# A change to a kernel

A Trainium2 kernel in raw Bass. Each change is traced through the code before it is run; then its result is given, and at the end why.

## The inputs

From the reference program:

~~~python
kernel_name = 'mk_adaln_ffn_d4_seqx_r8_4fa4eb'
~~~

The reference program's inputs, by name, type and shape:

~~~text
x: float32 [64, 32, 512]
cond_128: float32 [64, 128]
fside_S_0: float32 [32]
L0_cond_weight: float32 [32, 8, 9]
L0_cond_c_weight: float32 [32, 128]
L0_ffn_W_org: float32 [512, 512]
L0_ffn_lora_down: float32 [8, 512, 64]
L0_ffn_lora_up: float32 [8, 64, 512]
L0_ffn_lora_keys: float32 [8, 128]
L0_ffn_Wq: float32 [128, 512]
L1_cond_W0: float32 [128, 128]
L1_cond_b0: float32 [128]
L1_cond_W1: float32 [128, 128]
L1_cond_b1: float32 [128]
L1_cond_W2: float32 [128, 8]
L1_cond_b2: float32 [8]
L1_cond_weight: float32 [8, 32, 32, 1]
L1_cond_bias_k: float32 [8, 32]
L1_ffn_A_w: float32 [512, 512]
L1_ffn_B_w: float32 [512, 512]
L1_ffn_Wq_w: float32 [16, 512]
L1_ffn_keys: float32 [64, 16]
L2_cond_weight: float32 [32, 8, 9]
L2_cond_c_weight: float32 [32, 128]
L2_ffn_W: float32 [512, 512]
L2_ffn_b: float32 [512]
L2_ffn_A: float32 [512, 32]
L2_ffn_Bmat: float32 [32, 512]
L2_ffn_LiMEs: float32 [8, 32]
L3_cond_W0: float32 [128, 128]
L3_cond_b0: float32 [128]
L3_cond_W1: float32 [128, 128]
L3_cond_b1: float32 [128]
L3_cond_W2: float32 [128, 8]
L3_cond_b2: float32 [8]
L3_cond_weight: float32 [8, 32, 32, 1]
L3_cond_bias_k: float32 [8, 32]
L3_ffn_W: float32 [512, 512]
L3_ffn_bias: float32 [512]
L3_ffn_A: float32 [16, 16, 512]
L3_ffn_Bf: float32 [16, 512, 16]
L3_ffn_coeffs: float32 [16]
L3_ffn_scales: float32 [16]
~~~

## The kernel

This version passes the check below. Parts that the changes do not touch are left out, as marked.

~~~python
from contextlib import ExitStack
import concourse.bass as bass
from concourse import mybir
ALU = mybir.AluOpType
ACT = mybir.ActivationFunctionType
AX = mybir.AxisListType
F32 = mybir.dt.float32
F32R = mybir.dt.float32r
P = 128
B, S, D = 64, 32, 512
R, M = 4, 128
TB = P // S
NT = B // TB
G = 4
NG = NT // G
GB = G * TB
E0 = 8
K1 = 8
E1, RANK1 = 64, 8
Z2, E2 = 32, 8
ZS = 3 * Z2
SLICES = ZS + 2 * E2
EPS = 1e-6
TAKEN = -3.0e38
def columns(*sizes):
    starts = [0]
    for n in sizes:
        starts.append(starts[-1] + n)
    return starts
# ... lines 30 to 33 left out
def build(nc, t_in, out, scratch, scratch_agg, scratch_bias):
    ctx = ExitStack()
    with ctx:
        def sb(name, shape, dt=F32):
            return ctx.enter_context(nc.sbuf_tensor(name, shape, dt))
        def sem(name):
            return ctx.enter_context(nc.semaphore(name))
        WA_at = -(-nc.sbuf_base // 32) * 32
        WA = [[sb(f"wa{j}_{h}", [P, 4, D], F32R) for h in ("hi", "lo")] for j in range(3)]
        WB_at = -(-nc.sbuf_base // 32) * 32
        WB = [[sb(f"wb{j}_{h}", [P, 4, D], F32R) for h in ("hi", "lo")] for j in range(2)]
        worg, lora_dn, lora_up = WA
        w2, w3 = WA[0], WA[1]
        a1, b1 = WB
        ST_at = -(-nc.sbuf_base // 32) * 32
        ST = [sb(f"st_{h}", [P, G, D], F32R) for h in ("hi", "lo")]
        def over(name, shape, at, room_at, room, dt=F32):
            size = 4
            for n in shape[1:]:
                size *= n
            assert at + size <= room
            return nc.alloc_sbuf_tensor_at(name, shape, dt, offset=room_at + at)
        def over_wb(name, shape, at):
            return over(name, shape, at, WB_at, 4 * 4 * D * 4)
        def over_st(name, shape, at):
            return over(name, shape, at, ST_at, 2 * G * D * 4)
        def over_up(name, shape, at, dt=F32):
            return over(name, shape, WA_ROOM + at, WA_at, 3 * WA_ROOM // 2, dt)
        KB = 1024
        WA_ROOM = 2 * 2 * 4 * D * 4
# ... lines 64 to 81 left out
        scT = over_up("scT", [P, G * P], 4 * KB)
# ... lines 83 to 89 left out
        F = sb("F", [P, G, D])
        Y = [sb(f"y_{h}", [P, R, G * P], F32R) for h in ("hi", "lo")]
        xf_at = -(-nc.sbuf_base // 32) * 32
        xf = sb("xf", [P, G, TB, M])
        ZP = over("zp_r", [ZS + 2, G * P], 0, xf_at, G * D * 4, F32R)
        BM = over("bmat_r", [ZS + 2, D], 2 * KB, xf_at, G * D * 4, F32R)
        XH = [sb(f"xhat_{h}", [P, 2, TB, M + 2], F32R) for h in ("hi", "lo")]
        conv_w = [[sb(f"conv{j}_{h}", [P, 3, P], F32R) for h in ("hi", "lo")] for j in range(2)]
        MX = sb("mix", [P, G, P])
# ... lines 99 to 101 left out
        stage = sb("stage", [P, 2, D])
# ... lines 103 to 109 left out
        SLW = [sb(f"slice_{h}", [P, R, SLICES], F32R) for h in ("hi", "lo")]
# ... lines 111 to 132 left out
        lgs = sb("lgs", [P, 4, NT])
        e3w = sb("e3w", [P, 2])
        pb = [ctx.enter_context(nc.psum_tensor(f"bank{i}", [P, D], F32)) for i in range(8)]
        NAMES = """cst_in setup_in setup2_in kernels_in conv0_in conv2_in org_in dn_in up_in x_in stage_in w2s_in
            agg_stored agg_in out_done spill_done b3_in
            ones_set border_set conv_w_hi conv_w_lo ctx_ps ctx_ready
            tables_ps kq0_sb kq1_hi kq1_lo alt_sb slice_w_hi slice_w_lo bias3_added gelu_table
            hid_ps hid_sb att_ps att_max att_exp att_inv att_ready attT_ps attT_sb
            bias_ps bias_sb bias_stored bias_in agg_ps agg_sb org_lo raw_hi raw_lo
            xh_hi xh_lo y_ps y_f yt_ps y_hi y_lo ysum_done
            sc0_ps sc0_max sc0_exp sc0_inv coef_p coef_ps coef_sb h_ps h_f h_hi h_lo ff_ps x_new rows_sb
            stage_hi stage_lo mx_ready
            sct_ps sct_sb sc1_ps sc1_sb top_a took_a top_b took_b top_neg gate_exp gate_sum gate_ready
            z_ps zg_f zt_ps zt_hi zt_lo
            sl_ps sl_sb z2_sb anc_ps anc_sb anc_max anc_all anc_eps anc_inv
            lg_step lg_exp lg_sig w_ready wT_ps wT_sb pm_ps zp_ready zp_hi zp_lo ones2_set bm_hi bm_m bm_ready delta_ps delta_new
            e3_ready b3_ready w3_ps w3_f w3_hi w3_lo""".split()
        s = {n: sem(n) for n in NAMES}
        xf_in = [sem(f"xf_in{t}") for t in range(G)]
        block = ctx.enter_context(nc.Block())
        def upto(layer, i, t):
            return G * i + (layer * NT + t + 1)
        def mix_bank(i):
            return 4 + i if i else 0
        def alone(eng):
            eng.wait_ge(s["cst_in"], 16)
        def x_tile(i, t):
            return x[:, bass.ds(i * G + t, 1), :].rearrange("p a n -> p (a n)")
        def conv_view(v):
            return v.rearrange("p (b r o) -> p r b o", b=TB, r=R)
        def y_view(v, t):
            return v[:, :, t * P:(t + 1) * P].rearrange("p r (b o) -> p r b o", b=TB)
        @block.sync
        def _(sp):
            sp.dma_start(stage[:, 0, 0:3 * P], t_in["conv0"]).then_inc(s["conv0_in"], 16)
            xh_dram = t_in["x"].rearrange("(n b) i r m -> n (i r) b m", b=TB)
            sp.dma_start(xf[:, 0], xh_dram[0]).then_inc(xf_in[0], 16)
            sp.dma_start(xf[:, 1], xh_dram[1]).then_inc(xf_in[1], 16)
            sp.dma_start(setup[:, S_WQ0:S_ALL], t_in["setup"][:, S_WQ0:S_ALL]).then_inc(s["setup2_in"], 16)
            sp.dma_start(setup32[:, :], t_in["setup32"]).then_inc(s["setup2_in"], 16)
            sp.dma_start(raw_org, t_in["worg"]).then_inc(s["org_in"], 16)
            sp.dma_start(xf[:, 2], xh_dram[2]).then_inc(xf_in[2], 16)
            sp.dma_start(xf[:, 3], xh_dram[3]).then_inc(xf_in[3], 16)
            sp.dma_start(kernels[:, :, :], t_in["kernels"]).then_inc(s["kernels_in"], 16)
            sp.dma_start(stage[:, 1, 0:3 * P], t_in["conv2"]).then_inc(s["conv2_in"], 16)
            sp.dma_start(raw_dn[:, :, :], t_in["lora_dn"]).then_inc(s["dn_in"], 16)
            sp.dma_start(raw_up[:, :, :], t_in["lora_up"]).then_inc(s["up_in"], 16)
            x_tok = t_in["x"].rearrange("(n b) i r m -> (b i) n (r m)", b=TB)
            for i in range(NG):
                if i == NG - 1:
                    sp.wait_ge(s["org_lo"], 4)
                sp.dma_start(x[:, G * i:G * i + G, :], x_tok[:, G * i:G * i + G, :]).then_inc(s["x_in"], 16)
            sp.wait_ge(s["agg_sb"], 4)
            for j in range(2):
                sp.dma_start(scratch_agg[j], agg_out[:, j, :]).then_inc(s["agg_stored"], 16)
            sp.wait_ge(s["agg_stored"], 32)
            agg_dram = scratch_agg.rearrange("j (n b) (i o) -> j (b i) n o", b=TB, o=S)
            sp.dma_start(agg[:, :, :], agg_dram[0]).then_inc(s["agg_in"], 16)
            xh_rest = t_in["x"].rearrange("(n b) i r m -> n (i r) b m", b=TB)
            a1_dram = t_in["a1"].rearrange("p (c n) -> p c n", c=4)
            b1_dram = t_in["b1"].rearrange("p (c n) -> p c n", c=4)
            sp.wait_ge(s["conv_w_lo"], 2)
            for j, w in enumerate((a1_dram, b1_dram)):
                sp.dma_start(stage[:, j], w[:, 0, :]).then_inc(s["stage_in"], 16)
            with sp.Fori(0, NG - 1) as i:
                for t in range(G):
                    sp.wait_ge(s["xh_lo"], upto(0, i, t))
                    sp.dma_start(xf[:, t], xh_rest[bass.ds(i * G + (G + t), 1)].rearrange("a p b m -> (a p) b m")).then_inc(xf_in[t], 16)
                sp.wait_ge(s["stage_lo"], 2 * i + 2)
                for j, w in enumerate((a1_dram, b1_dram)):
                    sp.dma_start(stage[:, j], w[:, bass.ds(i + 1, 1), :].rearrange("p a n -> p (a n)")).then_inc(s["stage_in"], 16)
            sp.wait_ge(s["bias_sb"], 1)
            for j in range(2):
                sp.dma_start(scratch_bias[j], bias_out[:, j, :]).then_inc(s["bias_stored"], 16)
            sp.wait_ge(s["bias_stored"], 32)
            bias_dram = scratch_bias.rearrange("j b (a o) -> j a (b o)", a=1)
            sp.dma_start(y_bias[:, :], bias_dram[0].broadcast_to((P, B * S))).then_inc(s["bias_in"], 16)
            spill = scratch.rearrange("(n b) i r m -> n (b i) (r m)", b=TB)
            refill = scratch.rearrange("(n b) i r m -> n (i r) b m", b=TB)
            w2_dram = t_in["w2"].rearrange("p (c n) -> p c n", c=4)
            with sp.Fori(0, NG - 1) as i:
                sp.wait_ge(s["stage_lo"], i + 2 * NG)
                sp.dma_start(stage[:, 0], w2_dram[:, bass.ds(i, 1), :].rearrange("p a n -> p (a n)")).then_inc(s["w2s_in"], 16)
                for t in range(G):
                    sp.wait_ge(s["x_new"], upto(1, i, t))
                    sp.dma_start(spill[bass.ds(i * G + t, 1)].rearrange("a p n -> (a p) n"), x_tile(i, t)).then_inc(s["spill_done"], 16)
            sp.wait_ge(s["stage_lo"], 3 * NG - 1)
            sp.dma_start(stage[:, 0], w2_dram[:, NG - 1, :]).then_inc(s["w2s_in"], 16)
            for t in range(G):
                sp.wait_ge(s["y_ps"], upto(1, NG - 1, t))
                sp.wait_ge(s["spill_done"], 16 * (NT - G))
                sp.dma_start(xf[:, t], refill[t]).then_inc(xf_in[t], 16)
            for t in range(G):
                sp.wait_ge(s["x_new"], upto(1, NG - 1, t))
                sp.dma_start(spill[NT - G + t], x[:, NT - G + t, :]).then_inc(s["spill_done"], 16)
            sp.dma_start(a3_raw[:, :, :], t_in["a3"]).then_inc(s["b3_in"], 16)
            sp.dma_start(b3_raw[:, :, :], t_in["b3"]).then_inc(s["b3_in"], 16)
            sp.dma_start(w3_raw[:, :, :], t_in["w3"]).then_inc(s["b3_in"], 16)
            sp.dma_start(bmat[:, :], t_in["bmat"]).then_inc(s["b3_in"], 16)
            sp.dma_start(bias3[:, :], t_in["bias3"].broadcast_to((P, D))).then_inc(s["b3_in"], 16)
            sp.wait_ge(s["mx_ready"], NG)
            sp.dma_start(agg[:, :, :], agg_dram[1]).then_inc(s["agg_in"], 16)
# ... lines 235 to 237 left out
            with sp.Fori(0, NG - 1) as i:
                for t in range(G):
                    sp.wait_ge(s["xh_lo"], upto(1, i, t))
                    sp.dma_start(xf[:, t], refill[bass.ds(i * G + (G + t), 1)].rearrange("a p b m -> (a p) b m")).then_inc(xf_in[t], 16)
            out_tok = out.rearrange("(n b) i r m -> n (b i) (r m)", b=TB)
            with sp.Fori(0, NG) as i:
                for t in range(G):
                    sp.wait_ge(s["x_new"], upto(3, i, t))
                    sp.dma_start(out_tok[bass.ds(i * G + t, 1)].rearrange("a p n -> (a p) n"), x_tile(i, t)).then_inc(s["out_done"], 16)
            sp.wait_ge(s["out_done"], 16 * NT)
        @block.scalar
        def _(act):
            copy = nc.scalar.activation
            act.dma_start(setup[:, 0:S_WQ0], t_in["setup"][:, 0:S_WQ0]).then_inc(s["setup_in"], 16)
            act.dma_start(cst[:, :], t_in["cst"]).then_inc(s["cst_in"], 16)
            act.wait_ge(s["ones_set"], 1)
            nc.scalar.activation(act_table[:, :], ones[0:1, 0:1], ACT.Gelu).then_inc(s["gelu_table"], 1)
            def conv_w_hi(j):
                copy(conv_w[j][0][:, :, :].rearrange("p a n -> p (a n)"), stage[:, j, 0:3 * P], ACT.Copy).then_inc(s["conv_w_hi"], 1)
            def xhat_hi(layer, i, t):
                act.wait_ge(xf_in[t], 16 * i + 16 * (layer // 2 * NG + 1))
                copy(XH[0][:, t % 2, :, 1:M + 1], xf[:, t], ACT.Copy).then_inc(s["xh_hi"], 1)
            def conv_y_hi(layer, i, t):
                act.wait_ge(s["yt_ps"], upto(layer // 2, i, t))
                copy(y_view(Y[0], t), conv_view(pb[4 + t][:, :]), ACT.Copy).then_inc(s["y_hi"], 1)
            def gelu(k):
                for j in range(2):
                    act.wait_ge(s["hid_ps"], 2 * k + 2)
                    copy(hid[:, j, k, :], pb[6][:, (2 * k + j) * B:(2 * k + j + 1) * B], ACT.Gelu,
                         bias=cst[:, C_MB + 2 * j + k:C_MB + 2 * j + k + 1]).then_inc(s["hid_sb"], 1)
            def raw_hi(j, raw, c):
                copy(WA[j][0][:, c], raw[:, c, :], ACT.Copy).then_inc(s["raw_hi"], 1)
            def exp0(i):
                act.wait_ge(s["sc0_max"], i + 1)
                copy(sc_e[:, :], pb[0][0:GB, 0:E0], ACT.Exp, bias=sc_nm[:, 0:1], accum_out=sc_s[:, 0:1]).then_inc(s["sc0_exp"], 1)
                act.wait_ge(s["coef_ps"], i + 1)
                copy(coef[:, :, :], pb[1][:, 0:4 * GB].rearrange("p (c b) -> p c b", c=4), ACT.Copy).then_inc(s["coef_sb"], 1)
            def h_hi(i):
                for c in range(4):
                    act.wait_ge(s["h_f"], 4 * i + (c + 1))
                    copy(ST[0][:, c], F[:, c], ACT.Copy).then_inc(s["h_hi"], 1)
            def stage_hi(dst, i, slot):
                copy(dst[:, bass.ds(i, 1), :].rearrange("p a n -> p (a n)"), stage[:, slot], ACT.Copy).then_inc(s["stage_hi"], 1)
            def stage1_hi(i):
                act.wait_ge(s["stage_in"], 32 * i + 32)
                stage_hi(a1[0], i, 0)
                stage_hi(b1[0], i, 1)
# ... lines 285 to 305 left out
            act.wait_ge(s["border_set"], 4)
            copy(KQ1[0][:, :, 0:E1], pb[5][:, 64:64 + R * E1].rearrange("p (r e) -> p r e", r=R), ACT.Copy).then_inc(s["kq1_hi"], 1)
            for j in range(2):
                act.wait_ge(s["att_max"], 2)
# ... lines 310 to 313 left out
            act.wait_ge(s["attT_ps"], 1)
            copy(attT[:, :, :], pb[7][0:K1, 0:2 * B].rearrange("p (j b) -> p j b", j=2), ACT.Copy).then_inc(s["attT_sb"], 1)
            conv_y_hi(0, 0, 3)
            for j, (raw, loaded) in enumerate(((raw_dn, "dn_in"), (raw_up, "up_in"))):
                act.wait_ge(s[loaded], 16)
                for c in range(4):
                    raw_hi(1 + j, raw, c)
                for h in range(2):
                    act.wait_ge(s["agg_ps"], 2 * j + h + 1)
                    copy(agg_out[:, j, h * D:(h + 1) * D], pb[2 * j + h][0:B, :], ACT.Copy).then_inc(s["agg_sb"], 1)
            act.wait_ge(s["bias_ps"], 1)
            copy(bias_out[:, :, :], pb[2][0:B, 0:2 * S].rearrange("p (j o) -> p j o", j=2), ACT.Copy).then_inc(s["bias_sb"], 1)
            exp0(0)
            act.wait_ge(s["alt_sb"], 1)
            copy(SLW[0][:, :, :], slices, ACT.Copy).then_inc(s["slice_w_hi"], 1)
            act.wait_ge(s["slice_w_lo"], 1)
            h_hi(0)
            act.wait_ge(s["conv2_in"], 16)
            conv_w_hi(1)
            act.wait_ge(s["raw_lo"], 8)
            act.wait_ge(s["agg_stored"], 32)
            stage1_hi(0)
            def conv_layer(layer, i):
                for t in range(2):
                    xhat_hi(layer, i, t)
                for t in range(2, G):
                    act.wait_ge(s["y_ps"], upto(layer, i, t - 2))
                    xhat_hi(layer, i, t)
                for t in range(G):
                    conv_y_hi(layer, i, t)
            with act.Fori(1, NG) as i:
# ... lines 345 to 348 left out
            def row_copy(layer, i, t):
                act.wait_ge(s["y_ps"], upto(layer, i, t) - G)
                if layer == 1:
                    act.wait_ge(s["xh_lo"], NT)
                    act.wait_ge(s["x_new"], upto(0, i, t))
                else:
                    act.wait_ge(s["delta_new"], G * i + (t + 1))
                rows = xf[:, t].rearrange("p b m -> p (b m)") if layer == 1 else rows3[:, t]
                copy(rows, x_tile(i, t), ACT.Copy).then_inc(s["rows_sb"], 1)
            def mix_y_hi(layer, i, t):
                act.wait_ge(s["y_f"], upto(layer, i, t))
                copy(Y[0][:, :, t * P:(t + 1) * P], F[:, t].rearrange("p (r n) -> p r n", r=R), ACT.Copy).then_inc(s["y_hi"], 1)
            with act.Fori(0, NG) as i:
                for t in range(G):
                    row_copy(1, i, t)
                for t in range(G):
                    mix_y_hi(1, i, t)
                act.wait_ge(s["sct_ps"], i + 1)
                copy(scT[:, :], pb[0][:, :], ACT.Copy).then_inc(s["sct_sb"], 1)
                for t in range(G):
                    act.wait_ge(s["top_neg"], i + 1)
                    copy(ge[:, t], sc1[:, t], ACT.Exp, bias=g_nm[:, t:t + 1]).then_inc(s["gate_exp"], 1)
                act.wait_ge(s["w2s_in"], 16 * i + 16)
                stage_hi(w2[0], i, 0)
                for t in range(G):
                    act.wait_ge(s["zt_ps"], G * i + (t + 1))
                    copy(ST[0][:, t], pb[t][:, :], ACT.Copy).then_inc(s["zt_hi"], 1)
            with act.Fori(0, NG) as i:
                conv_layer(2, i)
                act.wait_ge(s["sl_ps"], i + 1)
                copy(sl_ring[ZS:SLICES, :].rearrange("p (j two) -> p j two", two=2),
# ... lines 380 to 382 left out
            act.wait_ge(s["y_ps"], 3 * NT)
            copy(BM[:, :], bmat[:, :], ACT.Copy).then_inc(s["bm_hi"], 1)
            act.wait_ge(s["lg_step"], 4)
            copy(lg[:, 3], lg[:, 2], ACT.Exp).then_inc(s["lg_exp"], 1)
            act.wait_ge(s["lg_step"], 8)
            copy(lg[:, 6], lg[:, 5], ACT.Exp, scale=-2.0).then_inc(s["lg_sig"], 1)
            def mix_w_sb(i):
                act.wait_ge(s["wT_ps"], i + 1)
                copy(w2T[:, i], pb[mix_bank(i)][0:E2, :], ACT.Copy).then_inc(s["wT_sb"], 1)
            def zp_hi(i):
                act.wait_ge(s["zp_ready"], i + 1)
                copy(ZP[0:ZS, :], zp[:, i], ACT.Copy).then_inc(s["zp_hi"], 1)
            def w3_hi(c):
                act.wait_ge(s["w3_f"], c + 1)
                copy(w3[0][:, c], w3_raw[:, c], ACT.Copy).then_inc(s["w3_hi"], 1)
            mix_w_sb(0)
            w3_hi(0)
# ... lines 400 to 412 left out
            with act.Fori(1, NG) as i:
                act.wait_ge(s["delta_ps"], G * i)
                act.wait_ge(s["zp_ready"], NG)
                copy(ZP[0:ZS, :], zp[:, bass.ds(i, 1), :].rearrange("p a n -> p (a n)"), ACT.Copy).then_inc(s["zp_hi"], 1)
                for t in range(G):
                    row_copy(3, i, t)
# ... lines 419 to 421 left out
        def _(pool):
            def lo(dst, v, hi):
                return nc.gpsimd.tensor_tensor(dst, v, hi.bitcast(F32), ALU.subtract)
            def conv_w_lo(j):
                pool.wait_ge(s["conv_w_hi"], j + 1)
                lo(conv_w[j][1][:, :, :].rearrange("p a n -> p (a n)"), stage[:, j, 0:3 * P],
                   conv_w[j][0][:, :, :].rearrange("p a n -> p (a n)")).then_inc(s["conv_w_lo"], 1)
            def xhat_lo(layer, i, t):
                pool.wait_ge(s["xh_hi"], upto(layer // 2, i, t))
                lo(XH[1][:, t % 2, :, 1:M + 1], xf[:, t], XH[0][:, t % 2, :, 1:M + 1]).then_inc(s["xh_lo"], 1)
            def raw_lo(j, raw, c):
                pool.wait_ge(s["raw_hi"], 4 * j + c + 1)
                lo(WA[j][1][:, c], raw[:, c, :], WA[j][0][:, c]).then_inc(s["raw_lo"], 1)
            def h_lo(i):
                for c in range(4):
                    pool.wait_ge(s["h_hi"], 4 * i + (c + 1))
                    lo(ST[1][:, c], F[:, c], ST[0][:, c]).then_inc(s["h_lo"], 1)
            def stage_lo(w, i, slot, n):
                pool.wait_ge(s["stage_hi"], n)
                lo(w[1][:, bass.ds(i, 1), :].rearrange("p a n -> p (a n)"), stage[:, slot],
                   w[0][:, bass.ds(i, 1), :].rearrange("p a n -> p (a n)")).then_inc(s["stage_lo"], 1)
            pool.wait_ge(s["xh_lo"], 2)
            for t in range(2, G):
                xhat_lo(0, 0, t)
            for c in range(4):
                raw_lo(1, raw_dn, c)
            for c in range(4):
                raw_lo(2, raw_up, c)
            h_lo(0)
            conv_w_lo(1)
            for j, w in enumerate((a1, b1)):
                stage_lo(w, 0, j, j + 1)
            with pool.Fori(1, NG) as i:
                for t in range(G):
                    xhat_lo(0, i, t)
                h_lo(i)
                for j, w in enumerate((a1, b1)):
                    stage_lo(w, i, j, 2 * i + (j + 1))
            def mixing(layer, i):
                pool.wait_ge(s["y_ps"], upto(layer, i, G - 1) - G)
                nc.gpsimd.tensor_tensor(
                    MX[:, :, :].rearrange("p t (b o) -> p t b o", b=TB),
                    agg[:, bass.ds(i * G, G), :].unsqueeze(2).broadcast_to((P, G, TB, S)),
                    cst[:, C_BLK:C_BLK + TB].unsqueeze(1).unsqueeze(3).broadcast_to((P, G, TB, S)), ALU.mult).then_inc(s["mx_ready"], 1)
            pool.wait_ge(s["agg_in"], 16)
            with pool.Fori(0, NG) as i:
# ... lines 468 to 472 left out
            pool.wait_ge(s["anc_max"], 2)
            nc.gpsimd.partition_all_reduce(amax_all[:, :], amax[:, :], P, bass.bass_isa.ReduceOp.max).then_inc(s["anc_all"], 1)
            def add_bias(i):
                for t in range(G):
                    pool.wait_ge(s["rows_sb"], upto(1, i, t))
                    nc.gpsimd.tensor_tensor(x_tile(i, t), x_tile(i, t), bias3[:, :], ALU.add).then_inc(s["bias3_added"], 1)
# ... lines 479 to 489 left out
        def _(dve):
            tt, stt, ts = nc.vector.tensor_tensor, nc.vector.scalar_tensor_tensor, nc.vector.tensor_scalar
            nc.vector.memset(ones[:, :], 1.0).then_inc(s["ones_set"], 1)
            for h in range(2):
                nc.vector.memset(XH[h][:, :, :, 0:M + 2:M + 1].bitcast(F32), 0.0).then_inc(s["border_set"], 1)
            for w in KQ1:
                nc.vector.memset(w[:, :, :].bitcast(F32), 0.0).then_inc(s["border_set"], 1)
            def conv_y(layer, i, t):
                dve.wait_ge(s["y_ps"], upto(layer, i, t))
                tt(F[:, t].rearrange("p (b m) -> p b m", b=TB), pb[t][:, :].rearrange("p (b m) -> p b m", b=TB),
                   ctx_b[:, layer // 2, bass.ds(i * GB + t * TB, TB)].unsqueeze(2).broadcast_to((P, TB, M)),
                   ALU.add).then_inc(s["y_f"], 1)
            def conv_y_lo(layer, i, t):
                dve.wait_ge(s["y_hi"], upto(layer, i, t))
                tt(y_view(Y[1], t), conv_view(pb[4 + t][:, :]), y_view(Y[0], t).bitcast(F32), ALU.subtract).then_inc(s["y_lo"], 1)
            def sum_rows(t):
                nc.vector.reduce_sum(ysum[:, :, t * TB:(t + 1) * TB], conv_view(pb[4 + t][:, :]), AX.X).then_inc(s["ysum_done"], 1)
            def add_to_x(layer, i, t, scale=None):
                dve.wait_ge(s["ff_ps"], upto(layer, i, t))
                if layer == 3:
                    dve.wait_ge(s["bias3_added"], G * i + (t + 1))
                xt = x_tile(i, t)
                if scale:
                    stt(xt, pb[4 + t][:, :], scale, xt, ALU.mult, ALU.add).then_inc(s["x_new"], 1)
                else:
                    tt(xt, pb[4 + t][:, :], xt, ALU.add).then_inc(s["x_new"], 1)
            def softmax0(i):
                dve.wait_ge(s["sc0_ps"], i + 1)
                nc.vector.reduce_max(sc_nm[:, :], pb[0][0:GB, 0:E0], AX.X, negate=True).then_inc(s["sc0_max"], 1)
                dve.wait_ge(s["sc0_exp"], i + 1)
                nc.vector.reciprocal(sc_r[:, :], sc_s[:, :]).then_inc(s["sc0_inv"], 1)
                dve.wait_ge(s["sc0_inv"], i + 1)
                ts(sc_p[:, :, :], sc_e[:, :].unsqueeze(2).broadcast_to((GB, E0, 64)), sc_r[:, 0:1], None, ALU.mult).then_inc(s["coef_p"], 1)
            def experts0(i):
                dve.wait_ge(s["coef_sb"], i + 1)
                for c in range(4):
                    dve.wait_ge(s["h_ps"], 4 * i + (c + 1))
                    tt(F[:, c].rearrange("p (b o) -> p b o", b=GB), pb[(c + 2) % 4][:, :].rearrange("p (b o) -> p b o", b=GB),
                       coef[:, c, :].unsqueeze(2).broadcast_to((P, GB, S)), ALU.mult).then_inc(s["h_f"], 1)
                dve.wait_ge(s["x_in"], 16 * NG)
                for t in range(G):
                    add_to_x(0, i, t)
            dve.wait_ge(s["conv_w_hi"], 1)
            tt(conv_w[0][1][:, :, :].rearrange("p a n -> p (a n)"), stage[:, 0, 0:3 * P],
               conv_w[0][0][:, :, :].rearrange("p a n -> p (a n)").bitcast(F32), ALU.subtract).then_inc(s["conv_w_lo"], 1)
            for t in range(2):
                dve.wait_ge(s["xh_hi"], t + 1)
                dve.wait_ge(s["border_set"], 2)
                tt(XH[1][:, t, :, 1:M + 1], xf[:, t], XH[0][:, t, :, 1:M + 1].bitcast(F32), ALU.subtract).then_inc(s["xh_lo"], 1)
            dve.wait_ge(s["cst_in"], 16)
            dve.wait_ge(s["ctx_ps"], 1)
# ... lines 541 to 544 left out
            for c in range(4):
                dve.wait_ge(s["raw_hi"], c + 1)
                tt(worg[1][:, c], raw_org[:, c, :], worg[0][:, c].bitcast(F32), ALU.subtract).then_inc(s["org_lo"], 1)
            conv_y(0, 0, 1)
            dve.wait_ge(s["att_ps"], 1)
# ... lines 550 to 553 left out
            tt(KQ1[1][:, :, 0:E1], pb[5][:, 64:64 + R * E1].rearrange("p (r e) -> p r e", r=R), KQ1[0][:, :, 0:E1].bitcast(F32),
               ALU.subtract).then_inc(s["kq1_lo"], 1)
            conv_y(0, 0, 2)
            conv_y_lo(0, 0, 0)
            sum_rows(0)
            for j in range(2):
                dve.wait_ge(s["att_exp"], j + 1)
                nc.vector.reciprocal(att_r[:, j:j + 1], att_s[:, j:j + 1]).then_inc(s["att_inv"], 1)
            for j in range(2):
                dve.wait_ge(s["att_inv"], j + 1)
# ... lines 564 to 572 left out
            tt(SLW[1][:, :, :], setup[:, S_SLICE:S_ALL].rearrange("p (r e) -> p r e", r=R), SLW[0][:, :, :].bitcast(F32),
               ALU.subtract).then_inc(s["slice_w_lo"], 1)
            tt(e3w[:, :], cst[:, C_E3:C_E3 + 2], cst[:, C_E3 + 2:C_E3 + 4], ALU.mult).then_inc(s["e3_ready"], 1)
            experts0(0)
            with dve.Fori(1, NG) as i:
# ... lines 578 to 585 left out
            def mix_y(layer, i, t):
                dve.wait_ge(s["y_ps"], upto(layer, i, t))
                tt(F[:, t].rearrange("p (r n) -> p r n", r=R), pb[t][:, :].rearrange("p (r n) -> p r n", r=R),
                   y_bias[:, bass.ds((i * G + t) * P, P)].unsqueeze(1).broadcast_to((P, R, P)), ALU.add).then_inc(s["y_f"], 1)
            def mix_y_lo(layer, i, t):
                dve.wait_ge(s["y_hi"], upto(layer, i, t))
                tt(Y[1][:, :, t * P:(t + 1) * P], F[:, t].rearrange("p (r n) -> p r n", r=R),
                   Y[0][:, :, t * P:(t + 1) * P].bitcast(F32), ALU.subtract).then_inc(s["y_lo"], 1)
            dve.wait_ge(s["bias_in"], 16)
            with dve.Fori(0, NG) as i:
                group_no = dve.snap(i + 1)
                tile_no = [dve.snap(G * i + (t + 1)) for t in range(G)]
                mix_y(1, i, 0)
                for t in range(1, G):
                    mix_y(1, i, t)
                    mix_y_lo(1, i, t - 1)
                mix_y_lo(1, i, G - 1)
                dve.wait_ge(s["sc1_ps"], group_no)
                nc.vector.tensor_copy(sc1[:, :, :], pb[1][:, :].rearrange("p (t e) -> p t e", t=G)[:, :, 0:E1]).then_inc(s["sc1_sb"], 1)
                alone(dve)
                dve.wait_ge(s["sc1_sb"], group_no)
                for t in range(G):
                    nc.vector.max(top[:, t, 0], sc1[:, t]).then_inc(s["top_a"], 1)
                dve.wait_ge(s["top_a"], tile_no[G - 1])
                ts(g_nm[:, :].unsqueeze(2), top[:, :, 0, 0:1], -1.0, None, ALU.mult).then_inc(s["top_neg"], 1)
                for t in range(G):
                    nc.vector.match_replace(g1[:, t], top[:, t, 0], sc1[:, t], TAKEN).then_inc(s["took_a"], 1)
                alone(dve)
                dve.wait_ge(s["took_a"], tile_no[G - 1])
                for t in range(G):
                    nc.vector.max(top[:, t, 1], g1[:, t]).then_inc(s["top_b"], 1)
                alone(dve)
                dve.wait_ge(s["top_b"], tile_no[G - 1])
                for t in range(G):
                    nc.vector.match_replace(g2[:, t], top[:, t, 1], g1[:, t], TAKEN).then_inc(s["took_b"], 1)
                dve.wait_ge(s["took_b"], tile_no[G - 1])
                for t in range(G):
                    dve.wait_ge(s["gate_exp"], tile_no[t])
                    stt(gate[:, t], g2[:, t], TAKEN, ge[:, t], ALU.is_equal, ALU.mult, accum_out=g_s[:, t:t + 1])\
                        .then_inc(s["gate_sum"], 1)
                dve.wait_ge(s["gate_sum"], tile_no[G - 1])
                nc.vector.reciprocal(g_r[:, :], g_s[:, :]).then_inc(s["gate_ready"], 1)
                dve.wait_ge(s["gate_ready"], group_no)
                for t in range(G):
                    dve.wait_ge(s["z_ps"], tile_no[t])
                    stt(F[:, t].rearrange("p (e r) -> p e r", e=E1), pb[4 + t][:, :].rearrange("p (e r) -> p e r", e=E1),
                        g_r[:, t:t + 1], gate[:, t].unsqueeze(2).broadcast_to((P, E1, RANK1)), ALU.mult, ALU.mult)\
                        .then_inc(s["zg_f"], 1)
                for t in range(G):
                    dve.wait_ge(s["zt_hi"], tile_no[t])
                    tt(ST[1][:, t], pb[t][:, :], ST[0][:, t].bitcast(F32), ALU.subtract).then_inc(s["zt_lo"], 1)
                for t in range(G):
                    add_to_x(1, i, t, scale=2.0)
            def split_bmat():
                dve.wait_ge(s["bm_hi"], 1)
                tt(BM[2 * Z2:ZS, :], bmat[2 * Z2:ZS, :], BM[2 * Z2:ZS, :].bitcast(F32), ALU.subtract).then_inc(s["bm_ready"], 1)
                ts(bmat_t[ZS:ZS + 2, :], BM[ZS:ZS + 2, :].bitcast(F32), cst[ZS:ZS + 2, C_LO:C_LO + 1], None, ALU.mult).then_inc(s["bm_m"], 1)
                nc.vector.memset(ZP[ZS:ZS + 2, :].bitcast(F32), 1.0).then_inc(s["ones2_set"], 1)
                dve.wait_ge(s["bm_m"], 1)
                stt(BM[ZS:ZS + 2, :], bmat[ZS:ZS + 2, :], cst[ZS:ZS + 2, C_LO + 1:C_LO + 2], bmat_t[ZS:ZS + 2, :], ALU.mult, ALU.add)\
                    .then_inc(s["bm_ready"], 1)
            def conv2_y(i, last=False):
                conv_y(2, i, 0)
                conv_y(2, i, 1)
# ... lines 650 to 655 left out
                dve.wait_ge(s["sl_ps"], i + 1)
                ts(z2[:, bass.ds(i * (G * P), G * P)], pb[0][0:ZS, :], 1.0, None, ALU.mult).then_inc(s["z2_sb"], 1)
                if last:
                    split_bmat()
# ... lines 660 to 673 left out
            for h in range(2):
                nc.vector.tensor_reduce(amax[:, h:h + 1], anc[:, :, h * E2:(h + 1) * E2], AX.XY, ALU.max,
                                        apply_absolute_value=True).then_inc(s["anc_max"], 1)
            add_to_x(2, NG - 1, 2)
            dve.wait_ge(s["anc_all"], 1)
            ts(ascale[:, :], amax_all[:, :], EPS, 2.0, ALU.max, ALU.mult).then_inc(s["anc_eps"], 1)
            dve.wait_ge(s["anc_eps"], 1)
            nc.vector.reciprocal(arecip[:, :], ascale[:, :]).then_inc(s["anc_inv"], 1)
            dve.wait_ge(s["anc_inv"], 1)
            step = [0]
            def then(ins):
                step[0] += 1
                ins.then_inc(s["lg_step"], 1)
                dve.wait_ge(s["lg_step"], step[0])
            def per_tile(v):
                return v.unsqueeze(2).broadcast_to((P, NT, E2))
# ... lines 690 to 709 left out
            then(nc.vector.reciprocal(lgs[:, 3], lgs[:, 2]))
            tt(lg[:, 0], lg[:, 7], per_tile(lgs[:, 3]), ALU.mult).then_inc(s["w_ready"], 1)
            def scale_z(i):
                dve.wait_ge(s["pm_ps"], i + 1)
                stt(zp[:, i], pb[mix_bank(i)][0:ZS, :], 0.5, z2[:, i * G * P:(i + 1) * G * P], ALU.mult, ALU.mult).then_inc(s["zp_ready"], 1)
            def zp_lo(i):
                dve.wait_ge(s["zp_hi"], i + 1)
                zp_i = zp[Z2:2 * Z2, bass.ds(i, 1), :].rearrange("p a n -> p (a n)")
                tt(ZP[Z2:2 * Z2, :], zp_i, ZP[Z2:2 * Z2, :].bitcast(F32), ALU.subtract).then_inc(s["zp_lo"], 1)
            def add_delta(i, t):
                dve.wait_ge(s["delta_ps"], G * i + (t + 1))
                xt = x_tile(i, t)
                tt(xt, pb[t][:, :], xt, ALU.add).then_inc(s["delta_new"], 1)
            def w3_sum(c):
                dve.wait_ge(s["w3_ps"], c + 1)
                tt(w3_raw[:, c], pb[4 + c][:, :], w3_raw[:, c], ALU.add).then_inc(s["w3_f"], 1)
            w3_sum(0)
            w3_sum(1)
# ... lines 728 to 765 left out
        def _(pe):
            mm = nc.tensor.matmul
            def mm3(out, lh, ll, rh, rl, first, last):
                mm(out, lh, rh, start=first, stop=False, skip_group_check=True)
                mm(out, lh, rl, start=False, stop=False, skip_group_check=True)
                return mm(out, ll, rh, start=False, stop=last, skip_group_check=True)
            def conv(layer, i, t):
                pe.wait_ge(s["xh_hi"], upto(layer // 2, i, t))
                pe.wait_ge(s["xh_lo"], upto(layer // 2, i, t))
                wh, wl = conv_w[layer // 2]
                for d in range(3):
                    last = mm3(pb[t][:, :].rearrange("p (b m) -> p b m", b=TB), wh[:, d, :], wl[:, d, :],
                               XH[0][:, t % 2, :, d:d + M], XH[1][:, t % 2, :, d:d + M], d == 0, d == 2)
                last.then_inc(s["y_ps"], 1)
            def turn(layer, i, t):
                pe.wait_ge(s["y_f"], upto(layer, i, t))
                for n in range(4):
                    last = nc.tensor.transpose(pb[4 + t][:, n * P:(n + 1) * P], F[:, t, n * P:(n + 1) * P], ident)
                last.then_inc(s["yt_ps"], 1)
            def bank_read(layer, i, t):
                pe.wait_ge(s["x_new"], upto(layer, i, t) - G)
            def from_y(layer, i, t, w, last_group=True, phases=range(R)):
                pe.wait_ge(s["y_hi"], upto(layer, i, t))
                pe.wait_ge(s["y_lo"], upto(layer, i, t))
                if layer == 0:
                    pe.wait_ge(s["ysum_done"], upto(layer, i, t))
                for r in phases:
                    last = mm3(pb[4 + t][:, :], Y[0][:, r, t * P:(t + 1) * P], Y[1][:, r, t * P:(t + 1) * P],
                               w[0][:, r, :], w[1][:, r, :], r == 0, last_group and r == R - 1)
                return last
            def scores0(i):
                pe.wait_ge(s["ysum_done"], upto(0, i, G - 1))
                for r in range(R):
                    last = mm(pb[0][0:GB, 0:E0], ysum[:, r, :], kq0[:, r, :], start=(r == 0), stop=(r == R - 1), skip_group_check=True)
                last.then_inc(s["sc0_ps"], 1)
            def coefficients0(i):
                pe.wait_ge(s["coef_p"], i + 1)
                for c in range(4):
                    last = mm(pb[1][:, c * GB:(c + 1) * GB], sc_p[:, 2 * c:2 * c + 2].rearrange("p e k -> p (e k)"),
                              cst[0:GB, 0:GB], start=(c == 0), stop=True, skip_group_check=True)
                last.then_inc(s["coef_ps"], 1)
            def h0(i):
                for c in range(4):
                    if c == 3:
                        pe.wait_ge(s["coef_sb"], i + 1)
                    for r in range(R):
                        last = mm3(pb[(c + 2) % 4][:, :], lora_dn[0][:, r, c * P:(c + 1) * P], lora_dn[1][:, r, c * P:(c + 1) * P],
                                   Y[0][:, r, :], Y[1][:, r, :], r == 0, r == R - 1)
                    last.then_inc(s["h_ps"], 1)
            def up0(i):
                for c in range(4):
                    pe.wait_ge(s["h_hi"], 4 * i + (c + 1))
                    pe.wait_ge(s["h_lo"], 4 * i + (c + 1))
                    for t in range(G):
                        last = mm3(pb[4 + t][:, :], ST[0][:, c, t * P:(t + 1) * P], ST[1][:, c, t * P:(t + 1) * P],
                                   lora_up[0][:, c, :], lora_up[1][:, c, :], False, c == 3)
                        if c == 3:
                            last.then_inc(s["ff_ps"], 1)
# ... lines 824 to 829 left out
            def hidden(k):
                for j in range(2):
                    w = S_MW + (2 * j + k) * P
                    mm(pb[6][:, (2 * k + j) * B:(2 * k + j + 1) * B], setup[:, w:w + P], condT if k == 0 else hid[:, j, 0, :],
                       start=(j == 0), stop=True, skip_group_check=True).then_inc(s["hid_ps"], 1)
            hidden(0)
            def tables(part):
                for r in range(R):
                    if part == 0:
                        last = mm(pb[5][:, r * E0:(r + 1) * E0], setup[:, S_WQ0 + r * M:S_WQ0 + (r + 1) * M], cst[:, C_KEYS0:C_KEYS0 + E0],
                                  start=(r == 0), stop=True, skip_group_check=True)
                    elif part == 1:
                        last = mm(pb[5][:, 32 + r * E2:32 + (r + 1) * E2], setup32[:, T_A2T + r * M:T_A2T + (r + 1) * M],
                                  setup32[:, T_LIMEST:T_LIMEST + E2], start=False, stop=True, skip_group_check=True)
                    else:
                        last = mm(pb[5][:, 64 + r * E1:64 + (r + 1) * E1], setup32[0:16, T_WQ1 + r * M:T_WQ1 + (r + 1) * M],
                                  setup32[0:16, T_KEYS1:T_KEYS1 + E1], start=False, stop=True, skip_group_check=True)
                last.then_inc(s["tables_ps"], 1)
            pe.wait_ge(s["conv_w_lo"], 1)
            pe.wait_ge(s["border_set"], 4)
            conv(0, 0, 0)
# ... lines 851 to 885 left out
            def mix_kernels(j):
                for h in range(2):
                    mm(pb[2 * j + h][0:B, :], attT[:, j, :], kernels[:, j, h * D:(h + 1) * D], start=True, stop=True)\
                        .then_inc(s["agg_ps"], 1)
# ... lines 890 to 923 left out
            def mix(layer, i, t):
                pe.wait_ge(s["mx_ready"], i + (layer // 2 * NG + 1))
                pe.wait_ge(s["rows_sb"], upto(layer // 2, i, t))
                for r in range(R):
                    rows = xf[:, t, r, :] if layer == 1 else rows3[:, t, r * M:(r + 1) * M]
                    last = mm(pb[t][:, r * P:(r + 1) * P], rows, MX[:, t], start=True, stop=True)
                last.then_inc(s["y_ps"], 1)
            def turn_z(i, t):
                pe.wait_ge(s["zg_f"], G * i + (t + 1))
                for c in range(4):
                    last = nc.tensor.transpose(pb[t][:, c * P:(c + 1) * P], F[:, t, c * P:(c + 1) * P], ident)
                last.then_inc(s["zt_ps"], 1)
            pe.wait_ge(s["stage_lo"], 2 * NG)
            with pe.Fori(0, NG) as i:
                for t in range(G):
                    mix(1, i, t)
                bank_read(1, i, 0)
                from_y(1, i, 0, a1).then_inc(s["z_ps"], 1)
                bank_read(1, i, G - 1)
                from_y(1, i, 1, a1, phases=range(1))
                pe.wait_ge(s["y_hi"], upto(1, i, G - 1))
                pe.wait_ge(s["y_lo"], upto(1, i, G - 1))
                for r in range(R):
                    last = mm3(pb[0][:, :], KQ1[0][:, r, :], KQ1[1][:, r, :], Y[0][:, r, :], Y[1][:, r, :], r == 0, r == R - 1)
                last.then_inc(s["sct_ps"], 1)
                from_y(1, i, 1, a1, phases=range(1, 2))
                pe.wait_ge(s["sct_sb"], i + 1)
                for t in range(G):
                    last = nc.tensor.transpose(pb[1][:, t * P:(t + 1) * P], scT[:, t * P:(t + 1) * P], ident)
                last.then_inc(s["sc1_ps"], 1)
                from_y(1, i, 1, a1, phases=range(2, R)).then_inc(s["z_ps"], 1)
                from_y(1, i, 2, a1).then_inc(s["z_ps"], 1)
                from_y(1, i, 3, a1, phases=range(R - 1))
                turn_z(i, 0)
                from_y(1, i, 3, a1, phases=range(R - 1, R)).then_inc(s["z_ps"], 1)
                for t in range(1, G):
                    turn_z(i, t)
                for t in range(G):
                    pe.wait_ge(s["zt_hi"], G * i + (t + 1))
                    pe.wait_ge(s["zt_lo"], G * i + (t + 1))
                    for c in range(4):
                        last = mm3(pb[4 + t][:, :], ST[0][:, t, c * P:(c + 1) * P], ST[1][:, t, c * P:(c + 1) * P],
                                   b1[0][:, c, :], b1[1][:, c, :], c == 0, c == 3)
                    last.then_inc(s["ff_ps"], 1)
            pe.wait_ge(s["stage_lo"], 3 * NG)
            pe.wait_ge(s["slice_w_lo"], 1)
            pe.wait_ge(s["conv_w_lo"], 2)
            with pe.Fori(0, NG) as i:
                conv(2, i, 0)
                pe.wait_ge(s["x_new"], upto(2, i, 2) - G)
                conv(2, i, 1)
# ... lines 975 to 1002 left out
            def merge_w3(c, k):
                return mm(pb[4 + c][:, :], a3_raw[:, k, c * M:(c + 1) * M], b3_scaled[:, k, :], start=(k == 0), stop=(k == 1))
# ... lines 1005 to 1011 left out
            def turn_w(i):
                for t in range(G):
                    last = nc.tensor.transpose(pb[mix_bank(i)][0:E2, t * P:(t + 1) * P], lg[:, 0, G * i + t], ident)
                last.then_inc(s["wT_ps"], 1)
            def mix_limes(i):
                pe.wait_ge(s["wT_sb"], i + 1)
                mm(pb[mix_bank(i)][0:ZS, :], cst[0:E2, C_LIMES:C_LIMES + ZS], w2T[:, i, :], start=True, stop=True).then_inc(s["pm_ps"], 1)
            def deltas(i):
                pe.wait_ge(s["zp_hi"], i + 1)
                pe.wait_ge(s["zp_lo"], i + 1)
                for t in range(G):
                    mm(pb[t][:, :], ZP[:, t * P:(t + 1) * P], BM[:, :], start=True, stop=True).then_inc(s["delta_ps"], 1)
            turn_w(0)
            merge_w3(3, 1).then_inc(s["w3_ps"], 1)
# ... lines 1026 to 1034 left out
            def apply_w3(i, t):
                from_y(3, i, t, w3).then_inc(s["ff_ps"], 1)
# ... lines 1037 to 1064 left out
def kernel(**inputs):
# ... lines 1066 to 1068 left out
    def a(name):
        return np.asarray(inputs[name])
    def dec(w):
        return w.reshape(*w.shape[:-1], M, R).swapaxes(-1, -2).reshape(w.shape)
    def chunks(w):
        return w.reshape(w.shape[0] // P, P, -1).swapaxes(0, 1)
    def banded(w):
        per = w.shape[1]
        out = np.zeros((S, R, 3, R, S), np.float32)
        for d in range(3):
            for rp in range(R):
                for r in range(R):
                    k = R * (d - 1) + rp - r + 4
                    if 0 <= k < w.shape[2]:
                        for g in range(S // per):
                            out[g * per:(g + 1) * per, rp, d, r, g * per:(g + 1) * per] = w[g * per:(g + 1) * per, :, k].T
        return out.reshape(P, 3 * P)
    def pack(rows, width, *parts):
        out = np.zeros((rows, width), np.float32)
        for at, v in parts:
            v = v.reshape(v.shape[0], -1)
            out[:v.shape[0], at:at + v.shape[1]] = v
        return out
    w2t = a("L2_ffn_W").T
    w3t = a("L3_ffn_W").T
    def rows_dec(w):
        return w.reshape(M, R, -1)
    two = ("L1", "L3")
    row = np.arange(P)
    cst = pack(P, C_ALL,
               (C_IDENT, np.eye(P)),
               (C_BLK, row[:, None] // S == np.arange(TB)),
               (C_FSIDE, np.tile(a("fside_S_0"), R)[:, None]),
# ... lines 1102 to 1105 left out
               (C_LIMES, np.tile(a("L2_ffn_LiMEs"), (1, 3))),
# ... lines 1107 to 1110 left out
    slices[:, :, 0:ZS] = np.tile(rows_dec(a("L2_ffn_A")), (1, 1, 3))
    slices[:, :, ZS + E2:] = rows_dec(w2t[:, 0:E2])
    setup = pack(P, S_ALL,
                 (S_COND, a("cond_128").T),
                 (S_CTX, np.concatenate([np.tile(a(f"{n}_cond_c_weight").T, (1, R)) for n in ("L0", "L2")], 1)),
# ... lines 1116 to 1146 left out
    t_in = {n: nc.dram_tensor(f"in_{n}", v.shape, mybir.dt.from_np(v.dtype), kind="ExternalInput").ap()
            for n, v in arrays.items()}
    out = nc.dram_tensor("out_x", (B, S, R, M), F32, kind="ExternalOutput").ap()
    scratch = nc.dram_tensor("scratch_x", (B, S, R, M), F32).ap()
    scratch_agg = nc.dram_tensor("scratch_agg", (2, B, S * S), F32).ap()
    scratch_bias = nc.dram_tensor("scratch_bias", (2, B, S), F32).ap()
# ... lines 1153 to 1157 left out
~~~

## The check

Each version is built for the chip and then run in the instruction-level simulator with its race detector on. The run must end, and the outputs must be finite and agree with the reference within bounds. A version can fail by a data race, a semaphore race, a deadlock, NaN or inf, wrong values, a read of memory that it has not written, or a refusal by the build. The simulator fills memory that was never written with NaN and refuses most reads of bytes that still belong to an earlier tile.

## Change 1, to the kernel above

~~~diff
--- before.py
+++ after.py
@@ -142,7 +142,7 @@
             xh_hi xh_lo y_ps y_f yt_ps y_hi y_lo ysum_done
             sc0_ps sc0_max sc0_exp sc0_inv coef_p coef_ps coef_sb h_ps h_f h_hi h_lo ff_ps x_new rows_sb
             stage_hi stage_lo mx_ready
-            sct_ps sct_sb sc1_ps sc1_sb top_a took_a top_b took_b top_neg gate_exp gate_sum gate_ready
+            sct_ps sct_sb_a sct_sb_b sc1_ps sc1_sb top_a took_a top_b took_b top_neg gate_exp gate_sum gate_ready
             z_ps zg_f zt_ps zt_hi zt_lo
             sl_ps sl_sb z2_sb anc_ps anc_sb anc_max anc_all anc_eps anc_inv
             lg_step lg_exp lg_sig w_ready wT_ps wT_sb pm_ps zp_ready zp_hi zp_lo ones2_set bm_hi bm_m bm_ready delta_ps delta_new
@@ -177,30 +177,36 @@
             sp.dma_start(stage[:, 1, 0:3 * P], t_in["conv2"]).then_inc(s["conv2_in"], 16)
             sp.dma_start(raw_dn[:, :, :], t_in["lora_dn"]).then_inc(s["dn_in"], 16)
             sp.dma_start(raw_up[:, :, :], t_in["lora_up"]).then_inc(s["up_in"], 16)
+            a1_dram = t_in["a1"].rearrange("p (c n) -> p c n", c=4)
+            b1_dram = t_in["b1"].rearrange("p (c n) -> p c n", c=4)
             x_tok = t_in["x"].rearrange("(n b) i r m -> (b i) n (r m)", b=TB)
             for i in range(NG):
                 if i == NG - 1:
                     sp.wait_ge(s["org_lo"], 4)
                 sp.dma_start(x[:, G * i:G * i + G, :], x_tok[:, G * i:G * i + G, :]).then_inc(s["x_in"], 16)
+            def next_xhat(i):
+                for t in range(G):
+                    sp.wait_ge(s["xh_lo"], upto(0, i, t))
+                    sp.dma_start(xf[:, t], xh_dram[bass.ds(i * G + (G + t), 1)].rearrange("a p b m -> (a p) b m")).then_inc(xf_in[t], 16)
+            def stage1_in(i, first=False):
+                if first:
+                    sp.wait_ge(s["conv_w_lo"], 2)
+                else:
+                    sp.wait_ge(s["stage_lo"], 2 * i)
+                for j, w in enumerate((a1_dram, b1_dram)):
+                    sp.dma_start(stage[:, j], w[:, bass.ds(i, 1), :].rearrange("p a n -> p (a n)")).then_inc(s["stage_in"], 16)
+            next_xhat(0)
             sp.wait_ge(s["agg_sb"], 4)
             for j in range(2):
                 sp.dma_start(scratch_agg[j], agg_out[:, j, :]).then_inc(s["agg_stored"], 16)
             sp.wait_ge(s["agg_stored"], 32)
             agg_dram = scratch_agg.rearrange("j (n b) (i o) -> j (b i) n o", b=TB, o=S)
             sp.dma_start(agg[:, :, :], agg_dram[0]).then_inc(s["agg_in"], 16)
-            xh_rest = t_in["x"].rearrange("(n b) i r m -> n (i r) b m", b=TB)
-            a1_dram = t_in["a1"].rearrange("p (c n) -> p c n", c=4)
-            b1_dram = t_in["b1"].rearrange("p (c n) -> p c n", c=4)
-            sp.wait_ge(s["conv_w_lo"], 2)
-            for j, w in enumerate((a1_dram, b1_dram)):
-                sp.dma_start(stage[:, j], w[:, 0, :]).then_inc(s["stage_in"], 16)
-            with sp.Fori(0, NG - 1) as i:
-                for t in range(G):
-                    sp.wait_ge(s["xh_lo"], upto(0, i, t))
-                    sp.dma_start(xf[:, t], xh_rest[bass.ds(i * G + (G + t), 1)].rearrange("a p b m -> (a p) b m")).then_inc(xf_in[t], 16)
-                sp.wait_ge(s["stage_lo"], 2 * i + 2)
-                for j, w in enumerate((a1_dram, b1_dram)):
-                    sp.dma_start(stage[:, j], w[:, bass.ds(i + 1, 1), :].rearrange("p a n -> p (a n)")).then_inc(s["stage_in"], 16)
+            stage1_in(0, first=True)
+            with sp.Fori(1, NG - 1) as i:
+                stage1_in(i)
+                next_xhat(i)
+            stage1_in(NG - 1)
             sp.wait_ge(s["bias_sb"], 1)
             for j in range(2):
                 sp.dma_start(scratch_bias[j], bias_out[:, j, :]).then_inc(s["bias_stored"], 16)
@@ -326,10 +332,10 @@
             exp0(0)
             act.wait_ge(s["alt_sb"], 1)
             copy(SLW[0][:, :, :], slices, ACT.Copy).then_inc(s["slice_w_hi"], 1)
+            act.wait_ge(s["conv2_in"], 16)
+            conv_w_hi(1)
             act.wait_ge(s["slice_w_lo"], 1)
             h_hi(0)
-            act.wait_ge(s["conv2_in"], 16)
-            conv_w_hi(1)
             act.wait_ge(s["raw_lo"], 8)
             act.wait_ge(s["agg_stored"], 32)
             stage1_hi(0)
@@ -364,7 +370,7 @@
                 for t in range(G):
                     mix_y_hi(1, i, t)
                 act.wait_ge(s["sct_ps"], i + 1)
-                copy(scT[:, :], pb[0][:, :], ACT.Copy).then_inc(s["sct_sb"], 1)
+                copy(scT[:, 0:G * P // 2], pb[0][:, 0:G * P // 2], ACT.Copy).then_inc(s["sct_sb_a"], 1)
                 for t in range(G):
                     act.wait_ge(s["top_neg"], i + 1)
                     copy(ge[:, t], sc1[:, t], ACT.Exp, bias=g_nm[:, t:t + 1]).then_inc(s["gate_exp"], 1)
@@ -447,8 +453,8 @@
                 raw_lo(1, raw_dn, c)
             for c in range(4):
                 raw_lo(2, raw_up, c)
+            conv_w_lo(1)
             h_lo(0)
-            conv_w_lo(1)
             for j, w in enumerate((a1, b1)):
                 stage_lo(w, 0, j, j + 1)
             with pool.Fori(1, NG) as i:
@@ -595,11 +601,16 @@
             with dve.Fori(0, NG) as i:
                 group_no = dve.snap(i + 1)
                 tile_no = [dve.snap(G * i + (t + 1)) for t in range(G)]
+                def zt_lo(t):
+                    dve.wait_ge(s["zt_hi"], tile_no[t])
+                    tt(ST[1][:, t], pb[t][:, :], ST[0][:, t].bitcast(F32), ALU.subtract).then_inc(s["zt_lo"], 1)
                 mix_y(1, i, 0)
                 for t in range(1, G):
                     mix_y(1, i, t)
                     mix_y_lo(1, i, t - 1)
                 mix_y_lo(1, i, G - 1)
+                dve.wait_ge(s["sct_ps"], group_no)
+                nc.vector.tensor_copy(scT[:, G * P // 2:], pb[0][:, G * P // 2:]).then_inc(s["sct_sb_b"], 1)
                 dve.wait_ge(s["sc1_ps"], group_no)
                 nc.vector.tensor_copy(sc1[:, :, :], pb[1][:, :].rearrange("p (t e) -> p t e", t=G)[:, :, 0:E1]).then_inc(s["sc1_sb"], 1)
                 alone(dve)
@@ -627,13 +638,14 @@
                 nc.vector.reciprocal(g_r[:, :], g_s[:, :]).then_inc(s["gate_ready"], 1)
                 dve.wait_ge(s["gate_ready"], group_no)
                 for t in range(G):
+                    if t == G - 1:
+                        zt_lo(0)
                     dve.wait_ge(s["z_ps"], tile_no[t])
                     stt(F[:, t].rearrange("p (e r) -> p e r", e=E1), pb[4 + t][:, :].rearrange("p (e r) -> p e r", e=E1),
                         g_r[:, t:t + 1], gate[:, t].unsqueeze(2).broadcast_to((P, E1, RANK1)), ALU.mult, ALU.mult)\
                         .then_inc(s["zg_f"], 1)
-                for t in range(G):
-                    dve.wait_ge(s["zt_hi"], tile_no[t])
-                    tt(ST[1][:, t], pb[t][:, :], ST[0][:, t].bitcast(F32), ALU.subtract).then_inc(s["zt_lo"], 1)
+                for t in range(1, G):
+                    zt_lo(t)
                 for t in range(G):
                     add_to_x(1, i, t, scale=2.0)
             def split_bmat():
@@ -947,7 +959,8 @@
                     last = mm3(pb[0][:, :], KQ1[0][:, r, :], KQ1[1][:, r, :], Y[0][:, r, :], Y[1][:, r, :], r == 0, r == R - 1)
                 last.then_inc(s["sct_ps"], 1)
                 from_y(1, i, 1, a1, phases=range(1, 2))
-                pe.wait_ge(s["sct_sb"], i + 1)
+                pe.wait_ge(s["sct_sb_a"], i + 1)
+                pe.wait_ge(s["sct_sb_b"], i + 1)
                 for t in range(G):
                     last = nc.tensor.transpose(pb[1][:, t * P:(t + 1) * P], scT[:, t * P:(t + 1) * P], ident)
                 last.then_inc(s["sc1_ps"], 1)
@@ -956,9 +969,11 @@
                 from_y(1, i, 3, a1, phases=range(R - 1))
                 turn_z(i, 0)
                 from_y(1, i, 3, a1, phases=range(R - 1, R)).then_inc(s["z_ps"], 1)
-                for t in range(1, G):
-                    turn_z(i, t)
-                for t in range(G):
+                turn_z(i, 1)
+                turn_z(i, 2)
+                for t in range(G):
+                    if t == 1:
+                        turn_z(i, 3)
                     pe.wait_ge(s["zt_hi"], G * i + (t + 1))
                     pe.wait_ge(s["zt_lo"], G * i + (t + 1))
                     for c in range(4):
~~~

### Trace

1. Hunks in order.
- Names: `sct_sb` becomes `sct_sb_a` and `sct_sb_b`.
- SP: `a1_dram`/`b1_dram` are defined earlier. `next_xhat(0)` is issued before the `agg_sb` wait. The loop becomes `Fori(1, NG - 1)` around `stage1_in(i)`, `next_xhat(i)`, with `stage1_in(NG - 1)` after it. Buffers: `xf`, `stage`.
- ACT: `conv_w_hi(1)` moves before the `slice_w_lo` wait and `h_hi(0)`.
- ACT: the `scT` copy covers columns 0:256 of `pb[0]` only.
- Pool: `conv_w_lo(1)` moves before `h_lo(0)`.
- DVE: a `zt_lo` helper, and a new copy of `pb[0]` columns 256:512 into `scT`.
- DVE: `zt_lo(0)` runs before the fourth gating product.
- PE: waits on both new semaphores.
- PE: `turn_z(i, 3)` moves behind the t=0 group of the `b1` matmuls.

2. SP loop counts. NT = 16, G = 4, NG = 4. Old order: stage 0; then for i = 0, 1, 2, tiles 4–7, 8–11, 12–15, each followed by stage i+1 behind `stage_lo >= 2i + 2`. New order: `next_xhat(0)` loads tiles 4–7; stage 0 follows; i=1 waits `stage_lo >= 2`, loads stage 1, then tiles 8–11; i=2 waits 4, loads stage 2, then tiles 12–15; `stage1_in(3)` waits 6. Every tile and weight chunk is loaded once, with the same thresholds. `xh_dram` has the same rearrangement as `xh_rest`.

3. Does the earlier `next_xhat(0)` overwrite `xf` too soon? It waits `xh_lo >= t + 1`. DVE increments for t = 0, 1; Pool starts t = 2, 3 only after `pool.wait_ge(s["xh_lo"], 2)`. Each low part follows its `xh_hi`, so the ACT and the low-part reads of `xf[:, t]` are both over. Can SP stall here for ever? `xh_lo` reaches 4 from `xhat_hi(0,0,2..3)`, which the convolutions feed; nothing printed there needs `agg_stored` or a later SP load. The ACT lines between (285 to 305) are left out, so their order is not judged.

4. Moved conv weights. `conv_w_hi(1)` keeps `act.wait_ge(s["conv2_in"], 16)`, and its load is issued early by SP. Pool waits `conv_w_hi >= 2`; ACT reaches that without `h_lo`, so there is no cycle. `conv_w_lo` has two writers, DVE (first) and Pool (second). Can Pool's increment meet the PE wait for 1? Pool first needs `xh_hi >= 3`, which ACT raises only after `y_ps` of tile 0, and PE passed `conv_w_lo >= 1` before that convolution. So the wait is already over. `stage` is reloaded behind `conv_w_lo >= 2`, after both reads of the conv weights.

5. The split of `scT`, i = 0. PE finishes the score matmuls into `pb[0][:, :]` and does `last.then_inc(s["sct_ps"], 1)`. ACT: `act.wait_ge(s["sct_ps"], i + 1)`, then reads `pb[0][:, 0:256]`. DVE: `dve.wait_ge(s["sct_ps"], group_no)`, then reads `pb[0][:, 256:]`. Both wait for value 1 of the same semaphore, and neither waits for `sct_sb_a` or `sct_sb_b` of the other. PE alone waits for both. The destinations are disjoint: scT bytes 0–1023 and 1024–2047 per partition.

6. Are the two reads legal side by side? `pb` is `[P, D]` F32, 512 × 4 = 2048 bytes, exactly one bank. Both reads cover all 128 partitions, hence all four quadrants. The Trainium skill's page on PSUM says that two different engines on one bank and quadrant at once raise `PSUM_COLLISION`, ScalarE read against VectorE read included, and disjoint columns do not help; readers mostly get wrong data. So the column split gives no protection.

7. Could another order separate them? Before its read, DVE finishes `mix_y_lo(1, i, G - 1)`. The score matmuls wait `y_lo` at upto(1, i, G - 1), so DVE is free and waiting when `sct_ps` rises. ACT has only `row_copy` and `mix_y_hi` before its wait, and the scores needed those as well. ACT and DVE are thus released by the same increment. The middle and last trips, values 2 to 4, are identical. Nothing orders the pair.

8. Is the pattern already present in the base kernel? `sl_ring[ZS:SLICES]` and `z2` both follow the slice matmul, with `z2` reading `pb[0][0:ZS]`, partitions 0–95; the ACT source line is left out, but its destination is partitions 96–111, a different quadrant. In `experts0`, DVE waits `coef_sb` before it reads `pb[1]`; in `exp0`, ACT waits `sc0_max`; the attention loop waits `att_max` for 2 before either j. `conv_y_lo` waits `y_hi`. The printed shared readings are separated by waits or quadrants; the new one is separated by neither.

9. Other hazards of the split. `pb[0]` is next written by `turn_z(i, 0)`, behind PE's two waits, so the reads are finished. `scT` is overwritten on the next trip only after a later `sct_ps`, which PE raises after its transposes of this trip. Those transposes read columns 0:512, all written by the two halves. The DVE copy is F32 from PSUM to SBUF, which is legal.

10. Gating and transposes. PE: `turn_z(0)`, last phase of tile 3 (`z_ps` 4), `turn_z(1)`, `turn_z(2)`, then waits `zt_hi >= 1` and `zt_lo >= 1`. DVE: products 0, 1, 2, then `zt_lo(0)` needs `zt_hi` 1, which ACT raises from `zt_ps` 1. Then product 3 gives `zg_f` 4. PE writes `pb[4]` for t=0, whose product was read before `zg_f` 1; then `turn_z(3)` waits `zg_f` 4, and `zt_ps` 4 releases ACT and DVE for t=3. No cycle. `ST[1][:, 0]` written early on trip i+1 follows `ff_ps` of trip i through `add_to_x`, so PE has read it.

11. Weighing. Reordering of loads, conv weights and transposes closes. The standing fault is the pair of unordered accesses to bank 0 by ACT and DVE over the same quadrants, released by the same `sct_ps` increment on every trip of layer 1. The bytes are disjoint and both are reads, so a detector that looks only at bytes would let it through and the values would then be right; a bank-aware one stops at i = 0. The forecast is a data race of the bank-conflict kind.

Verdict before the run: it fails with a data race (chance of passing: 27 in 100).

### Result

The version failed with a data race.

~~~text
PsumBankConflict: PSUM bank conflict (core 0): Activation READ(bank0) and the earlier DVE READ(bank0) both use PSUM bank 0, partitions 0-31, and nothing orders them: the earlier instruction is DVE instruction #123 and engine Activation is only synchronized with DVE instructions through #122.
Prior Instruction I-1361 : DVE TensorCopy wait:S[sct_ps]>=R[DVE_tmp_1358] out=[dt.float32@scT_70_set+256:[[512, 128], [1, 256]]] in=[dt.float32@bank0_set+256:[[512, 128], [1, 256]]]  update:S[sct_sb_b]++1
Current Instruction I-653 : ACT Activation wait:S[sct_ps]>=R[Activation_tmp_650] out=[dt.float32@scT_70_set:[[512, 128], [1, 256]]] in=[dt.float32@bank0_set:[[512, 128], [1, 256]], 0, 1, 0] func=ActivationFunctionType.Copy  update:S[sct_sb_a]++1
~~~

## Trying a fix

Steps 5 to 7 found this: DVE's `pb[0]` read (#123) and ACT's share bank 0, and DVE's order reaches ACT only through #122. A wait would serialise the halves; `pb[2]` is free between `mix_y` and `turn_z(i, 2)`, so the second half's scores can go there.

~~~diff
--- before.py
+++ after.py
@@ -611,5 +611,5 @@
                 mix_y_lo(1, i, G - 1)
                 dve.wait_ge(s["sct_ps"], group_no)
-                nc.vector.tensor_copy(scT[:, G * P // 2:], pb[0][:, G * P // 2:]).then_inc(s["sct_sb_b"], 1)
+                nc.vector.tensor_copy(scT[:, G * P // 2:], pb[2][:, G * P // 2:]).then_inc(s["sct_sb_b"], 1)
                 dve.wait_ge(s["sc1_ps"], group_no)
                 nc.vector.tensor_copy(sc1[:, :, :], pb[1][:, :].rearrange("p (t e) -> p t e", t=G)[:, :, 0:E1]).then_inc(s["sc1_sb"], 1)
@@ -956,6 +956,8 @@
                 pe.wait_ge(s["y_hi"], upto(1, i, G - 1))
                 pe.wait_ge(s["y_lo"], upto(1, i, G - 1))
-                for r in range(R):
-                    last = mm3(pb[0][:, :], KQ1[0][:, r, :], KQ1[1][:, r, :], Y[0][:, r, :], Y[1][:, r, :], r == 0, r == R - 1)
+                for h in range(2):
+                    part = slice(h * (G * P // 2), (h + 1) * (G * P // 2))
+                    for r in range(R):
+                        last = mm3(pb[2 * h][:, part], KQ1[0][:, r, :], KQ1[1][:, r, :], Y[0][:, r, part], Y[1][:, r, part], r == 0, r == R - 1)
                 last.then_inc(s["sct_ps"], 1)
                 from_y(1, i, 1, a1, phases=range(1, 2))
~~~

ACT now reads only bank 0 and DVE only bank 2 for the scores. PE's `y_lo` wait puts DVE's `mix_y` read of `pb[2]` before the new write, and both `sct_sb` waits precede `turn_z(i, 2)`. Each bank opens its own accumulation, and the final increment follows both groups. No semaphore count or allocation changes. The remaining risk is a fault later in the run that this stop hid, such as in the reordered gating; the trace closes that order. Chance of passing: 89 in 100.

The patched version passed the check.

The run confirms that the printed hunks hold together once ACT reads bank 0 and DVE bank 2; it does not test any hunk alone, and the patched version was not run on a chip. The patch cures the fault and adds no wait, so the halves may still overlap. It gives up the single set of score matmuls: 12 `mm` calls per trip become 24, each over half the columns, and a second bank is in use.

## Why change 1 failed

The Trainium skill's PSUM page supplies the rule: two engines in one bank and quadrant must be kept apart in time, reads included, and different columns do not help. Before the change ACT alone copied the scores out of `pb[0]`, so no second reader needed ordering.

A chip would be harmed if the reads overlap: that page reports `PSUM_COLLISION` and mostly wrong data for a ScalarE read against a VectorE read. This kernel was not run on a chip.

The trace in hindsight. Steps 5 to 7 decided it. The run settles the doubt in step 11 whether the detector looks at banks or only at bytes: two unordered reads of disjoint columns are refused. Step 3 left the order of the omitted ACT lines open, and step 8 judged the `sl_ring` copy by its destination, since its source line is not printed; neither bears on the fault. Step 4 takes ACT's wait for `y_ps` of tile 0 from omitted ACT lines too. Its conclusion also follows from printed lines: DVE raises `conv_w_lo` before `xh_lo`, and Pool waits for `xh_lo` of 2, so Pool's increment comes after the one that PE's wait counted. The closings in steps 2 to 4 and 10 are consistent with the patched version, which keeps the moved loads, conv weights and transposes and passes. Of step 9, the point about `pb[0]` carries over to `pb[2]`: PE still passes both `sct_sb` waits before `turn_z(i, 2)` writes it.

To carry over. When a PSUM evacuation is split by columns between ScalarE and VectorE, check whether both halves lie in one 2 KiB bank and share a quadrant; if so, one read must be ordered after the other, even though both only read, or the halves must be produced in different banks or quadrants.
